# A change to a kernel

A Trainium2 kernel in raw Bass. Each change is traced through the code before it is run; then its result is given, and at the end why.

## The inputs

From the reference program:

~~~python
kernel_name = 'mk_prb_d2_jaxref_r8_a083d4'
~~~

The reference program's inputs, by name, type and shape:

~~~text
L0_attn_hidden_states: float32 [8, 256, 512]
L0_attn_Wqkv: float32 [512, 544]
L0_attn_Wo: float32 [512, 512]
L0_ffn_A: float32 [4, 16, 512]
L0_ffn_B: float32 [4, 512, 16]
L0_ffn_Wr: float32 [4, 512]
L1_attn_Wq: float32 [512, 16, 32]
L1_attn_bq: float32 [16, 32]
L1_attn_Wk: float32 [512, 16, 1]
L1_attn_bk: float32 [16, 1]
L1_attn_Wv: float32 [512, 16, 1]
L1_attn_bv: float32 [16, 1]
L1_ffn_gate_wq: int32 [1792, 512]
L1_ffn_gate_scale: float32 [1792]
L1_ffn_up_wq: int32 [1792, 512]
L1_ffn_up_scale: float32 [1792]
L1_ffn_down_wq: int32 [512, 1792]
L1_ffn_down_scale: float32 [512]
~~~

## The kernel

This version passes the check below. Parts that the changes do not touch are left out, as marked.

~~~python
import math
from contextlib import ExitStack
import numpy as np
import concourse.bass as bass
from concourse import mybir
P = 128
BATCH, SEQ, HID = 8, 256, 512
NH, HD = 32, 16
CHUNK = 512
NCH = BATCH * SEQ // CHUNK
NT = CHUNK // P
NK = HID // P
NB = CHUNK // SEQ
HG = 4
NHG = NH // HG
NE, LR = 4, 16
INTER = 1792
NI = INTER // P
EPS = 1e-5
SCALE = HD ** -0.5
LORA_SCALE = 16.0 / math.sqrt(16.0)
PART_Q = [0, 0, 1, 0, 2, 1]
PART_K = [0, 1, 0, 2, 0, 1]
R_ALIBI = 6 * HD
R_MAX = R_ALIBI + 6
ROWS = R_MAX + 3
TOKC = 2 * HD + NE + NE * LR
C_V, C_L, C_M = HD, 2 * HD, 2 * HD + NE
C1 = 3 * HD
VC = 3 * HD + 1
XS = 256.0
HS = 2.0 ** -17
TR = 4
NJ = SEQ // TR
JT = P // TR
XSLOTS = 6
PSLOTS = 4
F32, BF16, F16, I32 = mybir.dt.float32, mybir.dt.bfloat16, mybir.dt.float16, mybir.dt.int32
ALU = mybir.AluOpType
ACT = mybir.ActivationFunctionType
AX = mybir.AxisListType
def max_groups():
    out, j = [], 0
    while j < NJ:
        n = 8
        while j + n > NJ or n * TR * (j + n) > 512:
            n -= 1
        out.append((j, n))
        j += n
    return out
MAXG = max_groups()
NMG = len(MAXG)
COST = {"attT": 0.6, "out": 4.36, "xT1": 0.95, "tok1": 1.75, "gate": 1.75, "up": 1.75, "half": 3.05, "down": 3.05,
        "xT0": 0.8, "tok": 2.15, "kT": 0.6, "q": 3.45}
def query_steps(c):
    return ([("x_load", c)] + [("ln0", c, t) for t in range(NT + 1)] + [("xT0", c, t) for t in range(NT)]
            + [("tok", c, 0), ("tok", c, 1), ("kT", c)] + [("q", c, m) for m in range(NK)])
def tail_steps(i):
    return [("out", i, t) for t in range(2)]
def turn(i):
    return [("attT", i, k) for k in range(3)]
def gate_up(c):
    return [(name, c, n) for n in range(NI) for name in ("gate", "up")]
def down(c):
    return [(name, c, t) for t in range(NT) for name in ("half", "down")]
def spread(items, points):
    total = sum(COST.get(s[0], 0.0) for _, s in items)
    out, spent, rest = [], 0.0, list(items)
    for n in range(points):
        here = []
        while rest and rest[0][0] <= n and (spent < total * (n + 1) / points - 0.5 or COST.get(rest[0][1][0], 0.0) == 0.0):
            spent += COST.get(rest[0][1][0], 0.0)
            here.append(rest.pop(0)[1])
        out.append(here)
    out[-1] += [s for _, s in rest]
    return out
def merge(a, b):
    out, na, nb = [], 0, 0
    while na < len(a) or nb < len(b):
        if nb >= len(b) or (na < len(a) and na * len(b) <= nb * len(a)):
            out.append(a[na])
            na += 1
        else:
            out.append(b[nb])
            nb += 1
    return out
KEPT = 3
def fill_items(c):
    items = []
    if c:
        items += [(1, s) for s in tail_steps(2 * c - 1)]
        items += [(1, ("ln1", c - 1, 2)), (1, ("ln1", c - 1, 3)), (1, ("ln1", c - 1, NT))]
        kept = down(c - 2)[-KEPT:] if c >= 2 else []
        items += [(1, s) for s in kept]
        items += [(1, ("xT1", c - 1, 2)), (1, ("xT1", c - 1, 3)), (1, ("tok1", c - 1, 1))]
    items += [(1, ("mix", c))]
    if c == 0:
        items += [(1, ("setup",))]
    gu = gate_up(c - 1) if c else []
    query = query_steps(c + 1) if c + 1 < NCH else []
    tail = tail_steps(2 * c)
    if c:
        first = [(1, s) for s in gu[0:2]] + [(1, ("att", c - 1))] + [(1, s) for s in gu[2:4]]
        first += [(1, ("att2", c - 1))] + [(1, s) for s in gu[4:6]] + [(1, ("att3", c - 1))]
        rest = gu[6:]
        items += first + [(1, s) for s in merge(rest[:12], query)]
        items += [(17, ("x1_load", c, 0)), (17, ("x1_load", c, 1))]
        items += [(17, s) for s in merge(rest[12:], tail)]
    else:
        items += [(2, s) for s in query] + [(17, ("x1_load", c, 0)), (17, ("x1_load", c, 1))] + [(17, s) for s in tail]
    items += [(17, ("ln1", c, 0)), (17, ("ln1", c, 1)), (17, ("ln1x", c, 2))]
    dn = down(c - 1)[:-KEPT] if c else []
    items += [(17, s) for s in dn[:1]] + [(17, ("xT1", c, 0))] + [(17, s) for s in dn[1:2]] + [(17, ("xT1", c, 1))]
    items += [(17, s) for s in dn[2:3]] + [(17, ("tok1", c, 0)), (17, ("x1_load", c, 2))]
    items += [(17, s) for s in dn[3:]] + [(17, ("x1_load", c, 3))]
    return items
MAX_FROM, MAX_TO = 5, 14
def schedule():
    out = [("start",), ("x_load", 0), ("consts",)]
    out += [("ln0", 0, 0), ("ln0", 0, 1)]
    for t in range(NT):
        out += [("xT0", 0, t)] + ([("ln0", 0, t + 2)] if t + 2 <= NT else [])
    out += [("tok", 0, 0), ("q", 0, 0), ("tok", 0, 1), ("q", 0, 1), ("kT", 0), ("q", 0, 2), ("q", 0, 3)]
    out += [("gather", 0), ("gather", 1), ("ffn_load",)]
    out += [("max", 0, n) for n in range(NMG)] + [("nm", 0)]
    last = None
    for c in range(NCH):
        items = fill_items(c)
        ready = items.index((17, ("x1_load", c, 0)))
        points = spread(items[:ready], 16) + spread([(int(s[0] == "out"), s) for _, s in items[ready:]], 16)
        for b in range(NB):
            i = 2 * c + b
            maxes = [("max", i + 1, n) for n in range(NMG)] if i + 1 < 2 * NCH else []
            done = 0
            for g in range(NHG):
                n = 16 * b + 2 * g
                out += [("exp", i, g, 0)] + ([("pv", *last)] if last else []) + [("exp", i, g, 1)]
                last = (i, g)
                out += points[n] + [("exp", i, g, 2), ("lo", i, g)] + (turn(i - 1) if i and g == 0 else [])
                for half in range(2):
                    if half:
                        out += points[n + 1]
                    at = 2 * g + half
                    upto = 0 if at < MAX_FROM else min(len(maxes), -(-len(maxes) * (at - MAX_FROM + 1) // (MAX_TO - MAX_FROM)))
                    out += maxes[done:upto]
                    if maxes and upto == len(maxes) and done < upto:
                        out += [("nm", i + 1)]
                    done = max(done, upto)
            assert done == len(maxes)
            if i + 2 < 2 * NCH:
                assert ("q", c + 1, NK - 1) in out
                out += [("gather", i + 2)]
    c = NCH - 1
    out += [("pv", *last)] + turn(2 * c + 1) + down(c - 1)[-KEPT:][:1] + tail_steps(2 * c + 1)
    out += [("ln1", c, 2), ("ln1", c, 3), ("ln1", c, NT)]
    out += down(c - 1)[-KEPT:][1:]
    out += [("xT1", c, 2), ("xT1", c, 3), ("tok1", c, 1)]
    gu = gate_up(c)
    out += gu[0:2] + [("att", c)] + gu[2:4] + [("att2", c)] + gu[4:6] + [("att3", c)] + gu[6:] + down(c)
    assert len(out) == len(set(out))
    return out
STEPS = schedule()
POOL_OF = {"xT0": "A", "tok": "A", "kT": "A", "q": "A", "pv": "A", "attT": "A", "out": "A",
           "xT1": "B", "tok1": "B", "gate": "B", "up": "B", "half": "B", "max": "M", "exp": "E"}
USE = {}
for _kind in "ABME":
    for _n, _s in enumerate([s for s in STEPS if POOL_OF.get(s[0]) == _kind]):
        USE[_s] = (_kind, _n)
def build(nc, x, wqkv, wo, lora_a, lora_b, wr, wq1, bq1, wk1, bk1, wv1, bv1,
          gate_w, gate_s, up_w, up_s, down_w, down_s, q_rows, k_cols, mask, ident_f, ident_b, tri, out):
    with ExitStack() as ctx:
        def sb(name, shape, dt):
            return ctx.enter_context(nc.sbuf_tensor(name, shape, dt))
        def sem(name):
            return ctx.enter_context(nc.semaphore(name))
        def bank(name):
            return ctx.enter_context(nc.psum_tensor(name, [P, 512], F32))
        identf = sb("identf", [P, P], F32)
        identb = sb("identb", [P, P], BF16)
        identp = sb("identp", [P, P], BF16)
        maskb = sb("maskb", [P, P], BF16)
        blk = sb("blk", [P, 8], F32)
        sel = sb("sel", [P, TR], F32)
        selb = sb("selb", [P, NH, TR], BF16)
        mwin = sb("mwin", [P, 8, 32], BF16)
        tri_sb = sb("tri_sb", [P, NE, NE], F32)
        wq_sb = sb("wq_sb", [P, NK, HID], F32)
        wtok = sb("wtok", [P, NK, TOKC], F32)
        wo_sb = sb("wo_sb", [P, NK + 1, HID], F32)
        w48f = sb("w48f", [P, NK, C1], F32)
        w48 = sb("w48", [P, NK, 3, C1], BF16)
        bias48 = sb("bias48", [P, C1], F32)
        wgu = sb("wgu", [P, 2, NK, INTER], F16)
        wd = sb("wd", [P, NI, HID], F16)
        sg = sb("sg", [P, NI], F32)
        su = sb("su", [P, NI], F32)
        sgx = sb("sgx", [P, NI], F32)
        sux = sb("sux", [P, NI], F32)
        sprod = sb("sprod", [P, NI], F32)
        cmax = sb("cmax", [P, 4], F32)
        dsb = sb("dsb", [P, HID], F32)
        xa = sb("xa", [P, NT, HID], F32)
        xT = xa[:, :, :].rearrange("p t (k n) -> p t k n", k=NK)
        st0 = sb("st0", [P, NT, 6], F32)
        mv0 = sb("mv0", [P, NT, 2], F32)
        rs0 = sb("rs0", [P, NT], F32)
        mhalf = sb("mhalf", [P, NT], F32)
        qs = sb("qs", [P, 2, 3, CHUNK], BF16)
        rq = sb("rq", [P, CHUNK], F32)
        kc = sb("kc", [P, NT, ROWS], BF16)
        kres = sb("kres", [P, NT, HD], F32)
        kk = sb("kk", [ROWS, 2, CHUNK], BF16)
        vv = sb("vv", [P, 2, NT, VC], BF16)
        vres = sb("vres", [P, NT, HD], F32)
        qq = sb("qq", [ROWS, NB, NH, SEQ], BF16)
        mx = sb("mx", [P, NB, NJ], F32)
        nres = sb("nres", [P, NJ], F32)
        nmp = sb("nmp", [P, NB, 3, NJ], BF16)
        e32 = sb("e32", [P, 2, CHUNK], F32)
        probs = sb("probs", [P, PSLOTS, 2, CHUNK], F16)
        rden = sb("rden", [P, 2 * HG], F32)
        osum = sb("osum", [P, 2 * HG, HD], F32)
        attn = sb("attn", [P, 2, HID], F32)
        midz = sb("midz", [P, NT, P], F32)
        attnT = sb("attnT", [P, NK + 1, SEQ], F32)
        lm = sb("lm", [P, NT, NE + NE * LR], F32)
        gate = sb("gate", [P, NT, NE], F32)
        gsum = sb("gsum", [P, NT], F32)
        gmx = sb("gmx", [P, NT], F32)
        gex = sb("gex", [P, NT, NE], F32)
        gcmp = sb("gcmp", [P, NT, NE, NE], F32)
        geq = sb("geq", [P, NT, NE, NE], F32)
        grk = sb("grk", [P, NT, NE], F32)
        x1 = sb("x1", [P, XSLOTS, HID], F32)
        st1 = sb("st1", [P, NT, 6], F32)
        mv1 = sb("mv1", [P, NT, 2], F32)
        rs1 = sb("rs1", [P, NT], F32)
        xs = sb("xs", [P, NT, 2, NK, P], F16)
        xs_flat = xs[:, :, :, :, :].rearrange("p t a k n -> p (t a k n)")
        xn1 = [xs_flat[:, t * 2 * HID:(t + 1) * 2 * HID].bitcast(F32) for t in range(NT)]
        wq1_st = xs_flat.bitcast(F32).rearrange("p (k d h) -> p k d h", k=NK, h=NH)
        t48 = sb("t48", [P, NT, C1], F32)
        kext = sb("kext", [P, 2, NT], F32)
        m1 = sb("m1", [P, 2, NT, HD], F32)
        den1 = sb("den1", [P, NT, HD], F32)
        o1 = sb("o1", [P, NT, HD], F32)
        hbuf = sb("hbuf", [P, 2, NI, CHUNK], F16)
        S = hbuf[:, 1, NI - 4:NI, :].rearrange("p i n -> p (i n)").bitcast(F32)\
            .rearrange("p (t d e) -> p t d e", t=NT, d=HD)
        ebuf = sb("ebuf", [P, 2, CHUNK], F32)
        hf = sb("hf", [P, 2, CHUNK], F32)
        ytmp = hf[:, 0, :]
        bq_st = ytmp.rearrange("p (d h) -> p d h", h=NH)
        w48r = hf[:, 1, 0:NK * C1].rearrange("p (k n) -> p k n", k=NK)
        pos_nat = probs[0:3 * NH, 0, 0, 0:SEQ].bitcast(BF16)
        pos_perm = probs[0:3 * NH, 1, 0, 0:SEQ].bitcast(BF16)
        BANKS = {k: [bank(f"{k}_bank0"), bank(f"{k}_bank1")] for k in "ABME"}
        s_x = [sem(f"x_tile{t}_loaded") for t in range(NT)]
        s_id, s_wt, s_wq, s_const = sem("identity_loaded"), sem("wtok_loaded"), sem("wq_loaded"), sem("constants_loaded")
        s_wo, s_w1 = sem("wo_loaded"), sem("layer1_small_loaded")
        s_qrow, s_posin, s_pos, s_posq = sem("slope_rows"), sem("pos_loaded"), sem("pos_permuted"), sem("pos_rows_placed")
        s_init, s_ffn = sem("pool_constants_set"), sem("ffn_weights_loaded")
        s_tab = sem("mask_tables_ready")
        s_cmax, s_call, s_wprep = sem("scale_product_ready"), sem("scale_maximum_ready"), sem("layer1_operands_ready")
        s_var0, s_eps0, s_rs0, s_xn0 = sem("variance0"), sem("variance0_plus_eps"), sem("rstd0"), sem("xn0_ready")
        s_var1, s_eps1, s_rs1, s_xn1 = sem("variance1"), sem("variance1_plus_eps"), sem("rstd1"), sem("xn1_ready")
        FULL = {k: [sem(f"{k}_bank0_full"), sem(f"{k}_bank1_full")] for k in "ABME"}
        FREE = {k: [sem(f"{k}_bank0_used"), sem(f"{k}_bank1_used")] for k in "ABME"}
        s_qh, s_qm, s_qp = sem("q_high"), sem("q_middle"), sem("q_low")
        s_qd = [sem(f"q_tile{m}_in_dram") for m in range(NK)]
        s_gather = [sem(f"q_batch{b}_gathered") for b in range(NB)]
        s_kc = sem("k_columns_ready")
        s_gd, s_ge, s_gated = sem("gate_differences"), sem("gate_exp"), sem("lora_middle_gated")
        s_norm = sem("attention_normalised")
        s_nmp = sem("max_parts_ready")
        s_nmrow = [sem(f"max_rows_placed{b}") for b in range(NB)]
        s_lo01, s_lo2 = sem("probs_low_by_pool"), sem("probs_low_by_vector")
        s_x1 = [sem(f"x1_slot{n}_loaded") for n in range(XSLOTS)]
        s_xh = sem("xs_high_ready")
        s_o1, s_x1o = sem("attention1_ready"), sem("attention1_added")
        s_sd, s_se, s_att1 = sem("scores1_ready"), sem("scores1_exp"), sem("attention1_done")
        s_sig, s_hh, s_hl = sem("gate_tanh"), sem("h_high_ready"), sem("h_low_ready")
        s_y = sem("y_ready")
        s_out = [sem(f"y_slot{n}_stored") for n in range(XSLOTS)]
        d_v = sem("vector_chain")
        def at_least(eng, s, v):
            if v > 0:
                eng.wait_ge(s, v)
        def psum(*step):
            kind, n = USE[step]
            return BANKS[kind][n % 2]
        def full(*step):
            kind, n = USE[step]
            return FULL[kind][n % 2]
        def free(*step):
            kind, n = USE[step]
            return FREE[kind][n % 2]
        def wait_full(eng, *step):
            kind, n = USE[step]
            eng.wait_ge(FULL[kind][n % 2], n // 2 + 1)
        def wait_free(eng, *step):
            kind, n = USE[step]
            at_least(eng, FREE[kind][n % 2], n // 2)
        def wait_used(eng, *step):
            kind, n = USE[step]
            eng.wait_ge(FREE[kind][n % 2], n // 2 + 1)
        def run(steps):
            for name, *args in STEPS:
                if name in steps:
                    steps[name](*args)
        x_v = x.rearrange("(c t p) h -> c p t h", p=P, t=NT)
        out_v = out.rearrange("(c t p) h -> c p t h", p=P, t=NT)
        q_dram = nc.dram_tensor("q_parts", [NH * HD, 3, NB, SEQ], BF16).ap()
# ... lines 314 to 322 left out
        N_GATHER = len(PART_Q)
        N_FFN = 2 * NK + 4
        @block.sync
        def _(sp):
            def x_load(c):
                if c:
                    wait_full(sp, "q", c - 1, NK - 1)
                for t in range(NT):
                    sp.dma_start(xa[:, t, :], x_v[c][:, t, :]).then_inc(s_x[t], 16)
                    if c == 0 and t == 0:
                        sp.dma_start(identf[:, :], ident_f).then_inc(s_id, 16)
            def consts():
                sp.dma_start(kc[:, :, R_ALIBI:ROWS], k_cols).then_inc(s_const, 16)
                sp.dma_start(identb[:, :], ident_b).then_inc(s_const, 16)
                sp.dma_start(maskb[:, :], mask).then_inc(s_const, 16)
                sp.dma_start(pos_nat, q_rows[3:6, :, 0:SEQ].rearrange("a h t -> (a h) t")).then_inc(s_posin, 16)
                for b in range(NB):
                    sp.dma_start(qq[R_ALIBI:R_ALIBI + 3, b, :, :], q_rows[0:3, :, 0:SEQ]).then_inc(s_qrow, 16)
                sp.wait_ge(s_pos, 1)
                for b in range(NB):
                    for a in range(3):
                        sp.dma_start(qq[R_ALIBI + 3 + a:R_ALIBI + 4 + a, b, :, :],
                                     pos_perm[a * NH:(a + 1) * NH, :]).then_inc(s_posq, 16)
            def q(c, m):
                sp.wait_ge(s_qp, c * NK + m + 1)
                sp.dma_start(q_dram[m * P:(m + 1) * P, :, :, :],
                             qs[:, m % 2, :, :].rearrange("p a (b t) -> p a b t", b=NB)).then_inc(s_qd[m], 16)
            def gather(i):
                c, b = i // 2, i % 2
                for m in range(NK):
                    sp.wait_ge(s_qd[m], 16 * (c + 1))
                if i >= 2:
                    wait_full(sp, "exp", i - 2, NHG - 1, 2)
                for g, part in enumerate(PART_Q):
                    sp.dma_start(qq[HD * g:HD * g + HD, b, :, :],
                                 q_dram[:, part, b, :].rearrange("(h d) t -> d h t", d=HD)).then_inc(s_gather[b], 16)
            def nm(i):
                b = i % 2
                sp.wait_ge(s_nmp, i + 1)
                for part in range(3):
                    sp.dma_start(qq[R_MAX + part:R_MAX + part + 1, b, :, :].rearrange("o h (r j) -> o (h r) j", r=TR),
                                 nmp[:, b, part, :]).then_inc(s_nmrow[b], 16)
            def x1_load(c, t):
                T = NT * c + t
                at_least(sp, s_out[T % XSLOTS], 16 * (T // XSLOTS))
                sp.dma_start(x1[:, T % XSLOTS, :], x_v[c][:, t, :]).then_inc(s_x1[T % XSLOTS], 16)
            def down(c, t):
                T = NT * c + t
                sp.wait_ge(s_y, T + 1)
                sp.dma_start(out_v[c][:, t, :], x1[:, T % XSLOTS, :]).then_inc(s_out[T % XSLOTS], 16)
# ... lines 373 to 378 left out
            def start():
                pool.memset(mhalf[:, :], -0.5).then_inc(s_init, 1)
                pool.memset(vv[:, :, :, 3 * HD:VC], 1.0).then_inc(s_init, 1)
                pool.wait_ge(s_init, 2)
                pool.memset(wo_sb[NE * LR:P, NK, :], 0.0).then_inc(s_init, 1)
                pool.wait_ge(s_init, 3)
                pool.memset(midz[:, :, NE * LR:P], 0.0).then_inc(s_init, 1)
                pool.wait_ge(s_init, 4)
            def ffn_load():
                pool.wait_ge(s_gather[1], 16 * N_GATHER)
                for k in range(NK):
                    pool.dma_start(wgu[:, 0, k, :], gate_w[k * P:(k + 1) * P, :]).then_inc(s_ffn, 16)
                    pool.dma_start(wgu[:, 1, k, :], up_w[k * P:(k + 1) * P, :]).then_inc(s_ffn, 16)
                wd_flat = wd[:, :, :].rearrange("p i n -> p (i n)")
                for n in range(NI * HID // INTER):
                    pool.dma_start(wd_flat[:, n * INTER:(n + 1) * INTER],
                                   down_w[:, n * INTER:(n + 1) * INTER]).then_inc(s_ffn, 16)
            def rstd(n, t, s_var, mv, rs, s_eps, s_rs):
                pool.wait_ge(s_var, n + 1)
                pool.tensor_scalar(rs[:, t:t + 1], mv[:, t, 1:2], EPS, None, ALU.add).then_inc(s_eps, 1)
                pool.wait_ge(s_eps, n + 1)
                pool.tensor_tensor(rs[:, t:t + 1], rs[:, t:t + 1], mhalf[:, t:t + 1], ALU.pow).then_inc(s_rs, 1)
            def ln0(c, t):
                if t < NT:
                    rstd(NT * c + t, t, s_var0, mv0, rs0, s_eps0, s_rs0)
            def ln1(c, t):
                if t < NT:
                    rstd(NT * c + t, t, s_var1, mv1, rs1, s_eps1, s_rs1)
            def setup():
                pool.wait_ge(s_cmax, 1)
                pool.partition_all_reduce(cmax[:, 1:2], cmax[:, 0:1], P, bass.bass_isa.ReduceOp.max).then_inc(s_call, 1)
            def q(c, m):
                wait_used(pool, "q", c, m)
                pool.tensor_scalar(qs[:, m % 2, 1, :], rq[:, :], 1.0, None, ALU.mult).then_inc(s_qm, 1)
                pool.wait_ge(s_qm, c * NK + m + 1)
                pool.tensor_tensor(qs[:, m % 2, 2, :], rq[:, :], qs[:, m % 2, 1, :], ALU.subtract).then_inc(s_qp, 1)
            def exp(i, g, w):
                u = 3 * (i * NHG + g) + w
                if w < 2:
                    wait_used(pool, "exp", i, g, w)
                    pool.tensor_tensor(probs[:, u % PSLOTS, 1, :], e32[:, u % 2, :], probs[:, u % PSLOTS, 0, :],
                                       ALU.subtract).then_inc(s_lo01, 1)
            def att3(c):
                pool.wait_ge(s_o1, c + 1)
                for t in range(NT):
                    x1v = x1[:, (NT * c + t) % XSLOTS, :].rearrange("p (d h) -> p d h", h=NH)
                    pool.tensor_tensor(x1v, x1v, o1[:, t, :].unsqueeze(2).broadcast_to([P, HD, NH]),
                                       ALU.add).then_inc(s_x1o, 1)
            def h_low(c, i):
                pool.wait_ge(s_hh, c * NI + i + 1)
                pool.tensor_tensor(hbuf[:, 1, i, :], hf[:, i % 2, :], hbuf[:, 0, i, :], ALU.subtract).then_inc(s_hl, 1)
            def up(c, i):
                if i:
                    h_low(c, i - 1)
            def half(c, t):
                if t == 0:
                    h_low(c, NI - 1)
# ... lines 436 to 439 left out
            def start():
                act.dma_start(wtok[:, :, 0:C_L], wqkv[:, HID:HID + 2 * HD].rearrange(kp, p=P)).then_inc(s_wt, 16)
                act.dma_start(wtok[:, :, C_L:C_M], wr.rearrange(kp, p=P)).then_inc(s_wt, 16)
                act.dma_start(wtok[:, :, C_M:TOKC], lora_a.rearrange(kp, p=P)).then_inc(s_wt, 16)
                act.dma_start(wq_sb[:, :, :], wqkv[:, 0:HID].rearrange(kp, p=P)).then_inc(s_wq, 16)
                act.dma_start(tri_sb[:, :, :], tri).then_inc(s_wo, 16)
                act.dma_start(wo_sb[:, 0:NK, :], wo.rearrange(kp, p=P)).then_inc(s_wo, 16)
                act.dma_start(wo_sb[0:NE * LR, NK, :], lora_b).then_inc(s_wo, 16)
            def gather(i):
                if i == 0:
                    for dst, src in layer1_small:
                        act.dma_start(dst, src).then_inc(s_w1, 16)
            def xT0(c, t):
                wait_full(act, "xT0", c, t)
                act.activation(xa[:, t, :], psum("xT0", c, t)[:, :], ACT.Copy).then_inc(free("xT0", c, t), 1)
            def q(c, m):
                n = c * NK + m
                wait_full(act, "q", c, m)
                if n >= 2:
                    act.wait_ge(s_qd[(m - 2) % NK], 16 * ((n - 2) // NK + 1))
                act.activation(qs[:, m % 2, 0, :].rearrange("p (b r j) -> p b r j", b=NB, r=TR),
                               psum("q", c, m)[:, :].rearrange("p (b j r) -> p b r j", b=NB, r=TR), ACT.Copy,
                               scale=SCALE).then_inc(s_qh, 1)
            def kT(c):
                wait_full(act, "kT", c)
                act.activation(kk[:, c % 2, :], psum("kT", c)[0:ROWS, 0:NT * P // 2].bitcast(BF16), ACT.Copy)\
                   .then_inc(free("kT", c), 1)
            def mix(c):
                act.wait_ge(s_gd, c + 1)
                act.activation(gex[:, :, :], gex[:, :, :], ACT.Exp).then_inc(s_ge, 1)
# ... lines 470 to 483 left out
            def attT(i, k):
                wait_full(act, "attT", i, k)
                if i:
                    wait_full(act, "out", i - 1, 1)
                if k < 2:
                    act.activation(attnT[:, 2 * k:2 * k + 2, :].rearrange("p k (t j r) -> p (k t) j r", t=2, r=TR),
                                   psum("attT", i, k)[:, :].rearrange("p (x r j) -> p x j r", x=4, r=TR),
                                   ACT.Copy).then_inc(free("attT", i, k), 1)
                else:
                    act.activation(attnT[:, NK, :], psum("attT", i, k)[:, 0:SEQ], ACT.Copy)\
                       .then_inc(free("attT", i, k), 1)
            def xT1(c, t):
                wait_full(act, "xT1", c, t)
                act.activation(xs[:, t, 0, :, :].rearrange("p k n -> p (k n)"), psum("xT1", c, t)[:, :], ACT.Copy,
                               scale=XS).then_inc(s_xh, 1)
            def att(c):
                act.wait_ge(s_sd, c + 1)
                act.activation(S[:, :, :, :], S[:, :, :, :], ACT.Exp, scale=SCALE).then_inc(s_se, 1)
            def h_high(c, i):
                wait_used(act, "up", c, i)
                act.activation(hbuf[:, 0, i, :], hf[:, i % 2, :], ACT.Copy).then_inc(s_hh, 1)
            def gate_(c, i):
                if c == 0 and i == 0:
                    act.wait_ge(s_wprep, 1)
                wait_full(act, "gate", c, i)
                if i >= 2:
                    wait_used(act, "up", c, i - 2)
                act.activation(ebuf[:, i % 2, :], psum("gate", c, i)[:, :], ACT.Tanh, scale=sgx[:, i:i + 1])\
                   .then_inc(s_sig, 1)
                if i:
                    h_high(c, i - 1)
            def half(c, t):
                if t == 0:
                    h_high(c, NI - 1)
# ... lines 518 to 521 left out
            def xT0(c, t):
                if c == 0 and t == 0:
                    pe.wait_ge(s_id, 16)
                pe.wait_ge(s_xn0, NT * c + t + 1)
                wait_free(pe, "xT0", c, t)
                for k in range(NK):
                    mm = pe.transpose(psum("xT0", c, t)[:, k * P:(k + 1) * P], xa[:, t, k * P:(k + 1) * P], identf[:, :])
                mm.then_inc(full("xT0", c, t), 1)
            def tok(c, w):
                if c == 0 and w == 0:
                    pe.wait_ge(s_wt, 48)
                wait_used(pe, "xT0", c, 2 * w + 1)
                wait_used(pe, "xT0", c, 2 * w)
                wait_free(pe, "tok", c, w)
                for t in (0, 1):
                    for k in range(NK):
                        mm = pe.matmul(psum("tok", c, w)[:, t * TOKC:(t + 1) * TOKC], xT[:, 2 * w + t, k, :],
                                       wtok[:, k, :], start=(k == 0), stop=(k == NK - 1))
                mm.then_inc(full("tok", c, w), 1)
            def kT(c):
                pe.wait_ge(s_kc, 2 * c + 2)
                if c == 0:
                    pe.wait_ge(s_const, 48)
                wait_free(pe, "kT", c)
                kb = psum("kT", c)[0:ROWS, 0:NT * P // 2].bitcast(BF16)
                for t in range(NT):
                    mm = pe.transpose(kb[:, t * P:(t + 1) * P], kc[:, t, :], identb[:, :])
                mm.then_inc(full("kT", c), 1)
            def q(c, m):
                if c == 0 and m == 0:
                    pe.wait_ge(s_wq, 16)
                    for t in range(NT):
                        wait_used(pe, "xT0", c, t)
                wait_free(pe, "q", c, m)
                for k in range(NK):
                    mm = pe.matmul(psum("q", c, m)[:, :].rearrange("p (t n) -> p t n", t=NT),
                                   wq_sb[:, k, m * P:(m + 1) * P], xT[:, :, k, :], start=(k == 0), stop=(k == NK - 1))
                mm.then_inc(full("q", c, m), 1)
# ... lines 560 to 625 left out
            def out_(i, t):
                if i == 0 and t == 0:
                    pe.wait_ge(s_wo, 48)
                if t == 0:
                    for k in range(3):
                        wait_used(pe, "attT", i, k)
                wait_free(pe, "out", i, t)
                for k in range(NK + 1):
                    mm = pe.matmul(psum("out", i, t)[:, :], attnT[:, k, t * P:(t + 1) * P], wo_sb[:, k, :],
                                   start=(k == 0), stop=(k == NK))
                mm.then_inc(full("out", i, t), 1)
            def xT1(c, t):
                pe.wait_ge(s_xn1, NT * c + t + 1)
                wait_free(pe, "xT1", c, t)
                for k in range(NK):
                    mm = pe.transpose(psum("xT1", c, t)[:, k * P:(k + 1) * P], xn1[t][:, k * P:(k + 1) * P],
                                      identf[:, :])
                mm.then_inc(full("xT1", c, t), 1)
# ... lines 644 to 657 left out
            def gate_or_up(name, c, i, m):
                wait_free(pe, name, c, i)
                for k in range(NK):
                    for part in (0, 1):
                        mm = pe.matmul(psum(name, c, i)[:, :].rearrange("p (t n) -> p t n", t=NT),
                                       wgu[:, m, k, i * P:(i + 1) * P], xs[:, :, part, k, :],
                                       start=(k == 0 and part == 0), stop=(k == NK - 1 and part == 1))
                mm.then_inc(full(name, c, i), 1)
            def gate_(c, i):
                if i == 0:
                    for t in range(NT):
                        wait_used(pe, "xT1", c, t)
                    if c == 0:
                        pe.wait_ge(s_ffn, 16 * N_FFN)
                gate_or_up("gate", c, i, 0)
            def up(c, i):
                gate_or_up("up", c, i, 1)
            def down_tiles(c, t, tiles):
                for i in tiles:
                    if t == 0:
                        pe.wait_ge(s_hl, c * NI + i + 1)
                    for part in (0, 1):
                        mm = pe.matmul(psum("half", c, t)[:, :], hbuf[:, part, i, t * P:(t + 1) * P], wd[:, i, :],
                                       start=(i == 0 and part == 0), stop=(i == NI - 1 and part == 1))
                return mm
            def half(c, t):
                wait_free(pe, "half", c, t)
                down_tiles(c, t, range(NI // 2))
            def down(c, t):
                down_tiles(c, t, range(NI // 2, NI)).then_inc(full("half", c, t), 1)
# ... lines 688 to 690 left out
        def _(dve):
            linked = [0]
            def link(ins):
                linked[0] += 1
                ins.then_inc(d_v, 1)
                dve.wait_ge(d_v, linked[0])
            def consts():
                dve.wait_ge(s_const, 48)
                dve.tensor_copy(identp[:, :].rearrange("p (r j) -> p r j", r=TR),
                                identb[:, :].rearrange("p (j r) -> p r j", r=TR))
                dve.tensor_reduce(blk[:, :], identb[:, 0:32].rearrange("p (g r) -> p g r", r=TR), AX.X, ALU.add)
                link(dve.tensor_reduce(sel[:, :], identb[:, :].rearrange("p (j r) -> p r j", r=TR), AX.X, ALU.add))
                dve.tensor_copy(selb[:, :, :], sel[:, :].unsqueeze(1).broadcast_to([P, NH, TR])).then_inc(s_tab, 1)
                dve.tensor_tensor(mwin[:, :, :], maskb[:, 0:32].unsqueeze(1).broadcast_to([P, 8, 32]),
                                  blk[:, :].unsqueeze(2).broadcast_to([P, 8, 32]), ALU.mult).then_inc(s_tab, 1)
                dve.wait_ge(s_posin, 16)
                dve.tensor_copy(pos_perm.rearrange("p (r j) -> p r j", r=TR),
                                pos_nat.rearrange("p (j r) -> p r j", r=TR)).then_inc(s_pos, 1)
            def stats(t, n, xin, st, mv, s_var):
                link(dve.bn_stats(st[:, t, :], xin))
                dve.bn_aggr(mv[:, t, :], st[:, t, :]).then_inc(s_var, 1)
            def ln0(c, t):
                if t < NT:
                    dve.wait_ge(s_x[t], 16 * (c + 1))
                    stats(t, NT * c + t, xa[:, t, :], st0, mv0, s_var0)
                if t:
                    dve.wait_ge(s_rs0, NT * c + t)
                    dve.tensor_scalar(xa[:, t - 1, :], xa[:, t - 1, :], mv0[:, t - 1, 0:1], rs0[:, t - 1:t],
                                      ALU.subtract, ALU.mult).then_inc(s_xn0, 1)
            def xn1_tile(c, t):
                dve.wait_ge(s_rs1, NT * c + t + 1)
                if c and t == 0:
                    wait_full(dve, "up", c - 1, NI - 1)
                dve.tensor_scalar(xn1[t], x1[:, (NT * c + t) % XSLOTS, :], mv1[:, t, 0:1], rs1[:, t:t + 1],
                                  ALU.subtract, ALU.mult).then_inc(s_xn1, 1)
            def ln1(c, t):
                if t < NT:
                    wait_used(dve, "out", 2 * c + t // 2, t % 2)
                    stats(t, NT * c + t, x1[:, (NT * c + t) % XSLOTS, :], st1, mv1, s_var1)
                if t in (1, 3, 4):
                    xn1_tile(c, t - 1)
            def ln1x(c, t):
                xn1_tile(c, t - 1)
# ... lines 734 to 755 left out
            def q(c, m):
                dve.wait_ge(s_qh, c * NK + m + 1)
                at_least(dve, s_qp, c * NK + m)
                for b in range(NB):
                    cols = slice(b * SEQ, (b + 1) * SEQ)
                    sub = dve.scalar_tensor_tensor(out=rq[:, cols].rearrange("p (r j) -> p r j", r=TR),
                                                   in0=psum("q", c, m)[:, cols].rearrange("p (j r) -> p r j", r=TR),
                                                   scalar=SCALE,
                                                   in1=qs[:, m % 2, 0, cols].rearrange("p (r j) -> p r j", r=TR),
                                                   op0=ALU.mult, op1=ALU.subtract)
                sub.then_inc(free("q", c, m), 1)
# ... lines 767 to 816 left out
            def max_(i, n):
                j0, count = MAXG[n]
                width = TR * (j0 + count)
                wait_full(dve, "max", i, n)
                dve.tensor_reduce(mx[:, i % 2, j0:j0 + count],
                                  psum("max", i, n)[:, 0:count * width].rearrange("p (g k) -> p g k", g=count), AX.X,
                                  ALU.max).then_inc(free("max", i, n), 1)
            def nm(i):
                c, b = i // 2, i % 2
                for n in (NMG - 2, NMG - 1):
                    wait_used(dve, "max", i, n)
                at_least(dve, s_nmrow[b], 48 * c)
                mv = mx[:, b, :]
                link(dve.tensor_scalar(nmp[:, b, 0, :], mv, -1.0, None, ALU.mult))
                link(dve.scalar_tensor_tensor(out=nres[:, :], in0=mv, scalar=-1.0, in1=nmp[:, b, 0, :],
                                              op0=ALU.mult, op1=ALU.subtract))
                link(dve.tensor_copy(nmp[:, b, 1, :], nres[:, :]))
                dve.tensor_tensor(nmp[:, b, 2, :], nres[:, :], nmp[:, b, 1, :], ALU.subtract).then_inc(s_nmp, 1)
            def lo(i, g):
                n = i * NHG + g
                u = 3 * n + 2
                wait_used(dve, "exp", i, g, 2)
                dve.tensor_tensor(probs[:, u % PSLOTS, 1, :], e32[:, u % 2, :], probs[:, u % PSLOTS, 0, :],
                                  ALU.subtract).then_inc(s_lo2, 1)
# ... lines 841 to 857 left out
            def out_(i, t):
                T = 2 * i + t
                dve.wait_ge(s_x1[T % XSLOTS], 16 * (T // XSLOTS + 1))
                wait_full(dve, "out", i, t)
                dve.tensor_tensor(x1[:, T % XSLOTS, :], psum("out", i, t)[:, :], x1[:, T % XSLOTS, :],
                                  ALU.add).then_inc(free("out", i, t), 1)
            def xT1(c, t):
                dve.wait_ge(s_xh, NT * c + t + 1)
                dve.scalar_tensor_tensor(out=xs[:, t, 1, :, :].rearrange("p k n -> p (k n)"),
                                         in0=psum("xT1", c, t)[:, :], scalar=XS,
                                         in1=xs[:, t, 0, :, :].rearrange("p k n -> p (k n)"), op0=ALU.mult,
                                         op1=ALU.subtract).then_inc(free("xT1", c, t), 1)
            def tok1(c, w):
                wait_full(dve, "tok1", c, w)
                dve.tensor_reduce(t48[:, 2 * w:2 * w + 2, :],
                                  psum("tok1", c, w)[:, 0:6 * C1].rearrange("p (t a n) -> p t n a", t=2, a=3),
                                  AX.X, ALU.add).then_inc(free("tok1", c, w), 1)
                if w == 1:
                    wait_used(dve, "tok1", c, 0)
                    wait_used(dve, "tok1", c, 1)
                    link(dve.scalar_tensor_tensor(out=t48[:, :, :], in0=t48[:, :, :], scalar=1.0 / XS,
                                                  in1=bias48[:, :].unsqueeze(1).broadcast_to([P, NT, C1]),
                                                  op0=ALU.mult, op1=ALU.add))
# ... lines 881 to 894 left out
            def att2(c):
                v = t48[:, :, 2 * HD:C1]
                s4 = S[:, :, :, :]
                dve.wait_ge(s_se, c + 1)
                link(dve.tensor_reduce(den1[:, :, :], s4, AX.X, ALU.add))
                link(dve.tensor_tensor(s4, s4, v.unsqueeze(2).broadcast_to([P, NT, HD, HD]), ALU.mult))
            def att3(c):
                dve.tensor_reduce(o1[:, :, :], S[:, :, :, :], AX.X, ALU.add).then_inc(s_att1, 1)
                link(dve.reciprocal(den1[:, :, :], den1[:, :, :]))
                dve.wait_ge(s_att1, c + 1)
                dve.tensor_tensor(o1[:, :, :], o1[:, :, :], den1[:, :, :], ALU.mult).then_inc(s_o1, 1)
            def up(c, i):
                dve.wait_ge(s_sig, c * NI + i + 1)
                if i >= 2:
                    dve.wait_ge(s_hl, c * NI + i - 1)
                dve.scalar_tensor_tensor(out=hf[:, i % 2, :], in0=ebuf[:, i % 2, :], scalar=1.0,
                                         in1=psum("gate", c, i)[:, :], op0=ALU.add,
                                         op1=ALU.mult).then_inc(free("gate", c, i), 1)
            def times_up(c, i):
                wait_used(dve, "gate", c, i)
                wait_full(dve, "up", c, i)
                dve.scalar_tensor_tensor(out=hf[:, i % 2, :], in0=psum("up", c, i)[:, :], scalar=sux[:, i:i + 1],
                                         in1=hf[:, i % 2, :], op0=ALU.mult, op1=ALU.mult)\
                   .then_inc(free("up", c, i), 1)
            def gate_(c, i):
                if i:
                    times_up(c, i - 1)
            def half(c, t):
                if t == 0:
                    times_up(c, NI - 1)
            def down(c, t):
                T = NT * c + t
                wait_full(dve, "half", c, t)
                if t == 0:
                    dve.wait_ge(s_hl, (c + 1) * NI)
                dve.wait_ge(s_x1o, T + 1)
                at_least(dve, s_y, T)
                dve.tensor_tensor(ytmp, psum("half", c, t)[:, :], dsb[:, :], ALU.mult).then_inc(free("half", c, t), 1)
                wait_used(dve, "half", c, t)
                dve.tensor_tensor(x1[:, T % XSLOTS, :], x1[:, T % XSLOTS, :], ytmp, ALU.add).then_inc(s_y, 1)
# ... lines 935 to 937 left out
def _parts(a, n=3):
    out, rest = [], np.asarray(a, np.float64)
    for _ in range(n):
        p = rest.astype(np.dtype("bfloat16"))
        out.append(p)
        rest = rest - p.astype(np.float64)
    return np.stack(out)
def _constants():
# ... lines 946 to 951 left out
    q_rows[3:6] = np.tile(_parts(-slopes[:, None] * pos[None, :]), (1, 1, NB))
# ... lines 953 to 956 left out
    return {
# ... lines 958 to 961 left out
        "tri": np.tile(np.tril(np.ones((NE, NE), np.float32), -1)[None], (P, 1, 1)),
    }
def kernel(**inputs):
# ... lines 965 to 984 left out
    for name, v in laid.items():
        v = np.ascontiguousarray(v)
        arrays[f"in_{name}"] = v
        args.append(nc.dram_tensor(f"in_{name}", v.shape, mybir.dt.from_np(v.dtype), kind="ExternalInput").ap())
    args.append(nc.dram_tensor("out_y", (BATCH * SEQ, HID), F32, kind="ExternalOutput").ap())
# ... lines 990 to 993 left out
~~~

## The check

Each version is built for the chip and then run in the instruction-level simulator with its race detector on. The run must end, and the outputs must be finite and agree with the reference within bounds. A version can fail by a data race, a semaphore race, a deadlock, NaN or inf, wrong values, a read of memory that it has not written, or a refusal by the build. The simulator fills memory that was never written with NaN and refuses most reads of bytes that still belong to an earlier tile. The race detector takes semaphore waits and drains, with what follows from them, as order. Queue order serves between TensorE's matmuls and transposes, except in the row-tile case below; on another engine it does not order a compute instruction's write after an earlier compute instruction's read, whatever the distance. It also counts as data races, when nothing orders them, two engines on one PSUM bank and 32-partition quadrant, reads included; two matmuls from different row tiles of one tiling mode into one bank and quadrant; and two Pool instructions in which different Q7 cores both read or both write the same 16 partitions, the cores being counted from each operand's start partition. A wait on an engine's compute instruction covers its earlier compute instructions. Most reads of SBUF or PSUM bytes last written under another tensor's name are refused, padding included.

## Change 1, to the kernel above

~~~diff
--- before.py
+++ after.py
@@ -84,7 +84,7 @@
             out.append(b[nb])
             nb += 1
     return out
-KEPT = 3
+KEPT = 0
 def fill_items(c):
     items = []
     if c:
~~~

### Trace

1. The diff has one hunk: `KEPT = 3` becomes `KEPT = 0`. It feeds `down(c - 2)[-KEPT:]` and `down(c - 1)[:-KEPT]` in `fill_items`, and `down(c - 1)[-KEPT:][:1]` and `[1:]` in `schedule`. No buffer or shape changes. The order of the `half`/`down` steps on every engine changes, and with it the B bank numbering in `USE`, the x1 slots with `s_out`, and hbuf timing.

2. Slices by hand. `down(c)` has 8 entries. In Python `-0` is 0, so `[-0:]` is the whole list and `[:-0]` is `[:0]`, which is empty. `kept` for c=2 is therefore all 8 entries of `down(0)`, and for c=3 all of `down(1)`. `dn` is `[]` for every c.

3. Does a step go missing or appear twice, so that the assertion or `USE` fails? `down(0)` comes in `fill_items(2)`, `down(1)` in `fill_items(3)`, `down(2)` at the end as `[:1]` plus `[1:]`, and `down(3)` last. Each appears once, so `assert len(out) == len(set(out))` holds. The index of `x1_load` in `items` still exists, and `out[-1] += ...` flushes every item before the assert on `("q", c + 1, NK - 1)`. Schedule construction succeeds. The effect is that `down(c-1)` moves from chunk c to chunk c+1.

4. Is hbuf overwritten by the next chunk before the late down reads it? In `fill_items(2)`, `kept` stands before `mix`, and `gu = gate_up(1)` and `att 1` come after it. So `down(0)` still precedes the chunk 1 writes in program order. Some att lines are left out, but the move does not put these writes ahead of the down matmuls. No finding here.

5. x1 slots with `XSLOTS = 6`. `x1_load(c, t)` on SP runs `at_least(sp, s_out[T % XSLOTS], 16 * (T // XSLOTS))`.
   - Chunk 0: T = 0..3, value 0, no wait.
   - Chunk 1, t=0,1: T = 4,5, value 0, no wait.
   - Chunk 1, t=2: T = 6, slot 0, wait `s_out[0] >= 16`.
   - Chunk 1, t=3: T = 7, slot 1, wait `s_out[1] >= 16`.

6. Who raises `s_out[0]` to 16? Only SP's own `down(0, 0)`: `sp.dma_start(out_v[c][:, t, :], x1[:, T % XSLOTS, :]).then_inc(s_out[T % XSLOTS], 16)`. In the old order, `dn[0:3]` held half 0, down 0, half 1, placed before `("x1_load", c, 2)`, so SP issued the store of tile 0 first. In the new order `x1_load(1, 2)` is in `fill_items(1)` and `down(0, 0)` is in `fill_items(2)`. SP's stream follows STEPS through `run`, so SP waits for an increment that only its own later instruction gives. No other engine's printed code increments `s_out`. SP never passes this point.

7. Does the stop spread, or could the run still end? Chunk 2 begins with `tail_steps(3)`. DVE `out_(3, 0)` has T = 6 and waits `s_x1[0] >= 16 * 2`, which needs the blocked load. DVE stops there at the latest, before `half(0, 0)` and `down(0, 0)`. The cycle is unbreakable.

8. B banks in chunk 1, checked for a second cycle. After `gate(0,13)` with use n and `up(0,13)` with use n+1, the next B uses are `xT1(1,0)` = n+2 and `xT1(1,1)` = n+3. PE's `wait_free` for n+2 needs gate 13 used, which DVE `up(0,13)` gives. The one for n+3 needs `free("up", 0, 13)`, which comes from `times_up(0, 13)`. DVE reaches that only in `half(0, 0)`, now in chunk 2. DVE's own `xT1(1, 1)` comes earlier and waits `s_xh`, which ACT gives only after PE fills that bank. PE waits DVE, DVE waits ACT, ACT waits PE: a second certain cycle, at `xT1(1, 1)`, just ahead of `x1_load(1, 2)` in STEPS.

9. Is there a race before the stop? The new neighbours in chunk 1 are `ln1x(1,2)`, the xT1 steps and `tok1(1,0)`. `xn1_tile(1, 0)` rewrites xs only after `wait_full(dve, "up", 0, 13)`, which covers all the PE reads of xs. x1 slots 4 and 5 are fresh. The B banks keep their full/free handshakes. Nothing unordered shows up in the printed lines.

10. Weighing: two cycles hold on every schedule, one across PE, DVE and ACT at `xT1(1, 1)` and one inside SP's queue at `x1_load(1, 2)`. No data comparison can be reached. The forecast is a deadlock in chunk 1.

Verdict before the run: it deadlocks (chance of passing: 2 in 100).

### Result

The version deadlocked.

~~~text
DeadlockException: Deadlock detected!
simulate(): machine quiescent with 33 timeline(s) still parked — deadlock:
  core 0 I-1562: parked on SemWait { wait: SyncWait { sync_type: semaphore, id: 131, ant_name: Some("B_bank1_full"), wait_mode: sem_ge_imm, wait_value: Some(18), wait_reg: None }, receive_overhead_ns: 8 }
  core 0 I-184: parked on SemWait { wait: SyncWait { sync_type: semaphore, id: 179, ant_name: Some("y_slot0_stored"), wait_mode: sem_ge_imm, wait_value: Some(16), wait_reg: None }, receive_overhead_ns: 0 }
  core 0 I-4631: parked on SemWait { wait: SyncWait { sync_type: semaphore, id: 139, ant_name: Some("B_bank1_used"), wait_mode: sem_ge_imm, wait_value: Some(17), wait_reg: None }, receive_overhead_ns: 29 }
  core 0 I-603: parked on SemWait { wait: SyncWait { sync_type: semaphore, id: 142, ant_name: Some("E_bank0_used"), wait_mode: sem_ge_imm, wait_value: Some(49), wait_reg: None }, receive_overhead_ns: 35 }
[cut]
~~~

## Trying a fix

Steps 6 and 8 hold: `y_slot0_stored` 16 (I-184) is `x1_load(1, 2)`; `B_bank1_used` 17 (I-4631) and `B_bank1_full` 18 (I-1562) match `xT1(1, 1)`, B use 35. Step 2's `-KEPT` slices set both off; all four need a split counted from the front.

~~~diff
--- before.py
+++ after.py
@@ -91,5 +91,5 @@
         items += [(1, s) for s in tail_steps(2 * c - 1)]
         items += [(1, ("ln1", c - 1, 2)), (1, ("ln1", c - 1, 3)), (1, ("ln1", c - 1, NT))]
-        kept = down(c - 2)[-KEPT:] if c >= 2 else []
+        kept = down(c - 2)[2 * NT - KEPT:] if c >= 2 else []
         items += [(1, s) for s in kept]
         items += [(1, ("xT1", c - 1, 2)), (1, ("xT1", c - 1, 3)), (1, ("tok1", c - 1, 1))]
@@ -110,5 +110,5 @@
         items += [(2, s) for s in query] + [(17, ("x1_load", c, 0)), (17, ("x1_load", c, 1))] + [(17, s) for s in tail]
     items += [(17, ("ln1", c, 0)), (17, ("ln1", c, 1)), (17, ("ln1x", c, 2))]
-    dn = down(c - 1)[:-KEPT] if c else []
+    dn = down(c - 1)[:2 * NT - KEPT] if c else []
     items += [(17, s) for s in dn[:1]] + [(17, ("xT1", c, 0))] + [(17, s) for s in dn[1:2]] + [(17, ("xT1", c, 1))]
     items += [(17, s) for s in dn[2:3]] + [(17, ("tok1", c, 0)), (17, ("x1_load", c, 2))]
@@ -152,7 +152,7 @@
                 out += [("gather", i + 2)]
     c = NCH - 1
-    out += [("pv", *last)] + turn(2 * c + 1) + down(c - 1)[-KEPT:][:1] + tail_steps(2 * c + 1)
+    out += [("pv", *last)] + turn(2 * c + 1) + down(c - 1)[2 * NT - KEPT:][:1] + tail_steps(2 * c + 1)
     out += [("ln1", c, 2), ("ln1", c, 3), ("ln1", c, NT)]
-    out += down(c - 1)[-KEPT:][1:]
+    out += down(c - 1)[2 * NT - KEPT:][1:]
     out += [("xT1", c, 2), ("xT1", c, 3), ("tok1", c, 1)]
     gu = gate_up(c)
~~~

`KEPT` stays 0: nothing is carried over, and all eight down steps of chunk c-1 run in chunk c. `down(0, 0)` precedes `x1_load(1, 2)`, and `half(0, 0)` calls `times_up(0, 13)` before `xT1(1, 1)`. The last three steps move ahead of `x1_load(c, 3)`; B handshakes and x1 store waits still point backwards. The left-out attention lines are the remaining, small risk. Chance of passing: 91 in 100.

The patched version passed the check.

The pass confirms that, with `KEPT` still 0, taking the split from the front removes both cycles and leaves no race or wrong value in the simulator; the patched version was not run on a chip. The fault is cured with no wait added. Given up is only the delay of the last three down steps, which the change meant to drop. No hunk was tested alone. The forecast's left-out attention lines remained a guess.

## Why change 1 failed

The rule comes from the code: each engine runs STEPS in order, so an increment that an engine gives itself must come before its own wait for it, and across engines the waits and the stream orders must not close a cycle. With `KEPT = 3`, `half(0,0)` stood before `xT1(1,0)`, and `down(0,0)` before `x1_load(1,2)`. A chip would likely hang too (not run): the Trainium skill's page "Debugging Trainium Hangs" names unsatisfiable semaphore waits as a cause.

The trace in hindsight. The forecast was right. Steps 2, 6 and 8 decided it. The last sentence of step 3 is loose: with `KEPT = 3` the last three entries of `down(c-1)` already stood in chunk c+1 (for c=3, of `down(2)`, after the last chunk), so only the first five move. The verdict does not rest on it. Step 3's "flushes every item" is too wide as well: at the assert with `b = 0` only the items ahead of `x1_load(c, 0)` are out, but the query steps are among them, so the assert holds. Recounted, step 8's n is 32. The messages show the waits of SP, PE and ACT, and DVE's wait on `s_xh` follows from the code, so both cycles are live; the patched version has neither. Step 4 touched left-out att lines, but the verdict does not rest on them. The wait on `E_bank0_used` >= 49 fits Pool at `exp(4,0,0)`, likely a consequence of ACT being parked.

To carry over. When a constant used as `[-K:]` and `[:-K]` becomes 0, evaluate both slices by hand, then follow each engine's in-order stream and check that every awaited increment, such as a slot's store or a bank's release, can still be reached without that same wait having passed.
